# First version of the fused four-layer conditional residual kernel: host-side layouts, per-batch channel matrices built on chip, low-rank time mixing, and hand-written semaphores across five engines

A Trainium2 kernel in raw Bass, reviewed for correctness before it was run.

## The reference

~~~python
import numpy as np
import jax
import jax.numpy as jnp
def _softmax(x, axis=-1):
    return jax.nn.softmax(x, axis=axis)
def _gelu(x):
    return jax.nn.gelu(x, approximate=True)
def _silu(x):
    return jax.nn.silu(x)
def _sigmoid(x):
    return jax.nn.sigmoid(x)
def _layernorm(x, axis=-1, eps=1e-05):
    m = jnp.mean(x, axis=axis, keepdims=True)
    v = jnp.var(x, axis=axis, keepdims=True)
    return (x - m) / jnp.sqrt(v + eps)
def _scatter_add(tgt, idx, src, axis=0):
    return tgt.at[idx].add(src)
def _segment_sum(src, seg, n):
    return jax.ops.segment_sum(src, seg, n)
kernel_name = 'mk_cond_resid_d4_seqx_r8_35803b'
def setup_inputs(seed: int=0):
    np.random.seed(seed)
    _w = jnp.asarray
    def _rec_inputs():
        import jax
        import jax.numpy as jnp
        _rk = jax.random.key(seed)
        x = -0.000125 + 0.9999 * jax.random.normal(jax.random.fold_in(_rk, 1), (32, 32, 256), jnp.float32)
        _lenS = 32 - jax.random.randint(jax.random.fold_in(_rk, 7), (32,), 0, max(1, 32 // 4) + 1, jnp.int32)
        _lenS2 = 32 - jax.random.randint(jax.random.fold_in(_rk, 8), (32,), 0, max(1, 32 // 4) + 1, jnp.int32)
        itok_B_0_7 = jax.random.randint(jax.random.fold_in(_rk, 11), (32,), 0, 8, jnp.int32)
        fside_8xS_0 = -0.00162727 + 0.0609077 * jax.random.normal(jax.random.fold_in(_rk, 12), (8, 32), jnp.float32)
        itok_B_0_3 = jax.random.randint(jax.random.fold_in(_rk, 13), (32,), 0, 4, jnp.int32)
        itok_B_1_198 = jax.random.randint(jax.random.fold_in(_rk, 14), (32,), 1, 199, jnp.int32)
        return (x, itok_B_0_7, fside_8xS_0, itok_B_0_3, itok_B_1_198)
    x, itok_B_0_7, fside_8xS_0, itok_B_0_3, itok_B_1_198 = _rec_inputs()
    def _L0_cond_setup():
        import jax, jax.numpy as jnp
        import numpy as np
        B, C, T = (64, 32, 256)
        D, N = (32, 8)
        key = jax.random.key(seed)
        k_x, k_s, k_w, k_b = jax.random.split(key, 4)
        scale = 1.0 / np.sqrt(C)
        x = jax.random.normal(k_x, (B, C, T), dtype=jnp.float32)
        subjects = jax.random.randint(k_s, (B,), 0, N, dtype=jnp.int64)
        weights = jax.random.normal(k_w, (N, C, D), dtype=jnp.float32) * scale
        bias = jax.random.normal(k_b, (N, D), dtype=jnp.float32) * scale
        return {'x': x, 'subjects': subjects, 'weights': weights, 'bias': bias}
    _L0_cond_all = _L0_cond_setup()
    _L0_cond_in = {k: v for k, v in _L0_cond_all.items() if k in ('weights',)}
    del _L0_cond_all
    def _L1_cond_setup():
        import jax, jax.numpy as jnp
        import numpy as np
        B, C, D, T, N_SUBJECTS = (128, 32, 32, 256, 8)
        key = jax.random.key(seed)
        kx, ks, kw = jax.random.split(key, 3)
        x = jax.random.normal(kx, (B, C, T), dtype=jnp.float32)
        subjects = jax.random.randint(ks, (B,), 0, N_SUBJECTS, dtype=jnp.int64)
        weights = jax.random.normal(kw, (N_SUBJECTS, C, D), dtype=jnp.float32) * (1.0 / C ** 0.5)
        return {'x': x, 'subjects': subjects, 'weights': weights}
    _L1_cond_all = _L1_cond_setup()
    _L1_cond_in = {k: v for k, v in _L1_cond_all.items() if k in ('weights',)}
    del _L1_cond_all
    def _L2_cond_setup():
        import jax, jax.numpy as jnp
        import numpy as np
        B, S, D_IN, D_OUT, R, E = (8, 256, 256, 256, 16, 4)
        key = jax.random.key(seed)
        ks = jax.random.split(key, 7)
        x = jax.random.normal(ks[0], (B, S, D_IN), dtype=jnp.float32)
        W_base = jax.random.normal(ks[1], (D_OUT, D_IN), dtype=jnp.float32) * 0.02
        Wt = jax.random.normal(ks[2], (D_IN, D_IN), dtype=jnp.float32) * 0.02
        A = jax.random.normal(ks[3], (E, R, D_IN), dtype=jnp.float32) * 0.02
        B_w = jax.random.normal(ks[4], (E, D_OUT, R), dtype=jnp.float32) * 0.02
        Wp = jax.random.normal(ks[5], (D_OUT, D_OUT), dtype=jnp.float32) * 0.02
        scaling = jnp.ones((E,), dtype=jnp.float32)
        adapter_idx = jax.random.randint(ks[6], (B,), 0, E)
        return {'x': x, 'W_base': W_base, 'Wt': Wt, 'A': A, 'B_w': B_w, 'Wp': Wp, 'scaling': scaling, 'adapter_idx': adapter_idx}
    _L2_cond_all = _L2_cond_setup()
    _L2_cond_in = {k: v for k, v in _L2_cond_all.items() if k in ('W_base', 'Wt', 'A', 'B_w', 'Wp', 'scaling')}
    del _L2_cond_all
    def _L3_cond_setup():
        import jax, jax.numpy as jnp
        import numpy as np
        B, C, T = (128, 32, 256)
        S, D = (200, 32)
        key = jax.random.key(seed)
        k1, k2, k3 = jax.random.split(key, 3)
        x = jax.random.normal(k1, (B, C, T), dtype=jnp.float32)
        conditions = jax.random.randint(k2, (B,), 0, S, dtype=jnp.int64)
        weights = jax.random.normal(k3, (S, C, D), dtype=jnp.float32) / jnp.sqrt(jnp.float32(C))
        return {'x': x, 'conditions': conditions, 'weights': weights}
    _L3_cond_all = _L3_cond_setup()
    _L3_cond_in = {k: v for k, v in _L3_cond_all.items() if k in ('weights',)}
    del _L3_cond_all
    return {'x': x, 'itok_B_0_7': itok_B_0_7, 'fside_8xS_0': fside_8xS_0, 'itok_B_0_3': itok_B_0_3, 'itok_B_1_198': itok_B_1_198, 'L0_cond_weights': _L0_cond_in['weights'], 'L1_cond_weights': _L1_cond_in['weights'], 'L2_cond_W_base': _L2_cond_in['W_base'], 'L2_cond_Wt': _L2_cond_in['Wt'], 'L2_cond_A': _L2_cond_in['A'], 'L2_cond_B_w': _L2_cond_in['B_w'], 'L2_cond_Wp': _L2_cond_in['Wp'], 'L2_cond_scaling': _L2_cond_in['scaling'], 'L3_cond_weights': _L3_cond_in['weights']}
def reference(x, itok_B_0_7, fside_8xS_0, itok_B_0_3, itok_B_1_198, L0_cond_weights, L1_cond_weights, L2_cond_W_base, L2_cond_Wt, L2_cond_A, L2_cond_B_w, L2_cond_Wp, L2_cond_scaling, L3_cond_weights):
    import jax
    import jax.numpy as jnp
    def _L0_cond_ref(x, subjects, weights, bias):
        import jax, jax.numpy as jnp
        import numpy as np
        B, C, T = (64, 32, 256)
        D, N = (32, 8)
        w = weights[subjects]
        b = bias[subjects]
        out = jnp.einsum('bct,bcd->bdt', x, w)
        out = out + b[:, :, None]
        return out
    def _L1_cond_ref(x, subjects, weights):
        import jax, jax.numpy as jnp
        import numpy as np
        B, C, D, T, N_SUBJECTS = (128, 32, 32, 256, 8)
        w = weights[subjects]
        out = jnp.einsum('bct,bcd->bdt', x, w)
        return out
    def _L2_cond_ref(x, W_base, Wt, A, B_w, Wp, scaling, adapter_idx):
        import jax, jax.numpy as jnp
        import numpy as np
        B, S, D_IN, D_OUT, R, E = (8, 256, 256, 256, 16, 4)
        base = jnp.einsum('bsi,oi->bso', x, W_base)
        h = jnp.einsum('bsi,ji->bsj', x, Wt)
        Ab = A[adapter_idx]
        Bb = B_w[adapter_idx]
        sc = scaling[adapter_idx]
        z = jnp.einsum('bsj,brj->bsr', h, Ab)
        l = jnp.einsum('bsr,bor->bso', z, Bb)
        lora_out = jnp.einsum('bso,po->bsp', l, Wp) * sc[:, None, None]
        return base + lora_out
    def _L3_cond_ref(x, conditions, weights):
        import jax, jax.numpy as jnp
        import numpy as np
        B, C, T = (128, 32, 256)
        S, D = (200, 32)
        w = weights[conditions]
        return jnp.einsum('bct,bcd->bdt', x, w)
    x = x + _L0_cond_ref(x, itok_B_0_7, L0_cond_weights, fside_8xS_0)
    x = x + _L1_cond_ref(x, itok_B_0_7, L1_cond_weights)
    x = x + _L2_cond_ref(x, L2_cond_W_base, L2_cond_Wt, L2_cond_A, L2_cond_B_w, L2_cond_Wp, L2_cond_scaling, itok_B_0_3)
    x = x + _L3_cond_ref(x, itok_B_1_198, L3_cond_weights)
    return x
_drawn_inputs = setup_inputs
def setup_inputs(seed=0):
    import zlib
    import numpy as np
    out = dict(_drawn_inputs(seed))
    spreads = {'L2_cond_scaling': (1.0, 0.6)}
    factors = {'L2_cond_Wt': 8.0, 'L2_cond_A': 8.0, 'L2_cond_B_w': 8.0, 'L2_cond_Wp': 8.0}
    for name, (base, spread) in spreads.items():
        noise = np.random.default_rng([zlib.crc32(name.encode()), seed]).standard_normal(out[name].shape)
        drawn = base * np.exp(spread * noise) if base else spread * noise
        out[name] = jnp.asarray(drawn.astype(out[name].dtype))
    for name, factor in factors.items():
        out[name] = (out[name] * factor).astype(out[name].dtype)
    return out
~~~

## The kernel

A first version; none has passed the check yet.

The kernel uses the fact that L0, L1 and L3 mix channels while L2 mixes time. It folds the three channel layers into one 32×32 matrix and one bias vector per batch element. Subject weights are selected by a one-hot matmul and condition weights by an indirect gather, and both are regrouped by 32×32 vector transposes. Four batch elements are packed block-diagonally per matmul, and the result is multiplied by (I + W_base^T) plus a masked low-rank term accumulated in the same PSUM bank. Named semaphores and eight hand-assigned PSUM banks let the engines overlap.

~~~python
import concourse.bass as bass
from concourse import mybir
from contextlib import ExitStack
B, C, T = 32, 32, 256
SUBJECTS, CONDITIONS = 8, 200
EXPERTS, RANK = 4, 16
P = 128
J = P // C
G = B // J
KC = T // P
ER = EXPERTS * RANK
R4 = P // B
C8 = C // R4
SROWS = SUBJECTS * R4
QW = C + R4
SW = 2 * C8 * C + C
def cond_resid(nc, idx_col, idx_row, subj, const, ab, wtp, x, wb, w3, out):
    fp32, i32 = mybir.dt.float32, mybir.dt.int32
    ALU = mybir.AluOpType
    with ExitStack() as ctx:
        def sb(name, shape, dt=fp32):
            return ctx.enter_context(nc.sbuf_tensor(name, shape, dt))
        def sem(name):
            return ctx.enter_context(nc.semaphore(name))
        cond_col = sb("cond_col", [P, 2], i32)
        cond_rows = sb("cond_rows", [P, 1], i32)
        rows_sb = sb("rows_sb", [P, 2 * B], i32)
        subj_sb = sb("subj_sb", [SROWS + R4, SW + P])
        const_sb = sb("const_sb", [P, 3 + C + P])
        ab_sb = sb("ab_sb", [P, KC, 2, ER])
        wtp_sb = sb("wtp_sb", [P, 2, KC, T])
        x_sb = sb("x_sb", [P, G, T])
        m_sb = sb("m_sb", [P, KC, T])
        subject_of, expert_of, scale_of = (const_sb[:, i:i + 1] for i in range(3))
        eye_c = const_sb[:, 3:3 + C]
        eye_p = const_sb[:, 3 + C:3 + C + P]
        table = subj_sb[:, 0:SW]
        onehot = subj_sb[:, SW:SW + P]
        w3_rows = sb("w3_rows", [P, C8 * C])
        l3raw = sb("l3raw", [P, G, C])
        l3 = sb("l3", [P, G, C])
        l10 = sb("l10", [P, G, SW // C * R4])
        qt = sb("qt", [P, G, QW])
        bd = sb("bd", [P, G, P])
        ql3 = sb("ql3", [P, G, C])
        ones = sb("ones", [P, P])
        cb = sb("cb", [P, G, J, C])
        x2t = sb("x2t", [P, G, KC, P])
        gt = sb("gt", [P, KC, ER])
        h = sb("h", [ER, T])
        mask = sb("mask", [ER, B])
        z = sb("z", [ER, G * P])
        y = sb("y", [P, G, T])
        bank = [ctx.enter_context(nc.psum_tensor(f"bank{i}", [P, 512], fp32)) for i in range(8)]
        sel_ps = bank[0][:, 0:2 * C8 * C]
        selb_ps = bank[1][:, 0:C]
        qt_ps = bank[1][:, C:C + G * QW].rearrange("p (g c) -> p g c", g=G)
        gt_ps = bank[2][:, 0:KC * ER].rearrange("p (k n) -> p k n", k=KC)
        h_ps = bank[2][0:ER, T:2 * T]
        p_ps = bank[3][:, 0:G * C].rearrange("p (g d) -> p g d", g=G)
        c_ps = [bank[4], bank[5]]
        a_ps = [bank[6], bank[7], bank[0], bank[1]]
        z_ps = [bank[4], bank[5]]
        y_ps = [bank[2], bank[3], bank[6], bank[7], bank[0], bank[1]]
        cond_loaded, rows_loaded, subj_loaded, const_loaded = map(sem, ("cond_l", "rows_l", "subj_l", "const_l"))
        ab_loaded, wt_loaded, wp_loaded, wb_loaded, w3_loaded = map(sem, ("ab_l", "wt_l", "wp_l", "wb_l", "w3_l"))
        x_loaded = [sem(f"x_l{i}") for i in range(2)]
        stored = sem("stored")
        ones_done, bd_cleared, cond_rows_done = sem("ones_done"), sem("bd_cleared"), sem("cond_rows_done")
        onehot_done, sel_done, l10_done = sem("onehot_done"), sem("sel_done"), sem("l10_done")
        qt_mm, qt_done, l3raw_done, l3_done = sem("qt_mm"), sem("qt_done"), sem("l3raw_done"), sem("l3_done")
        p_mm, bd_act, bd_dve, ql3_done = sem("p_mm"), sem("bd_act"), sem("bd_dve"), sem("ql3_done")
        c_mm, c_done = sem("c_mm"), sem("c_done")
        gh_mm, gh_done, m_done, mask_done = sem("gh_mm"), sem("gh_done"), sem("m_done"), sem("mask_done")
        a_mm, x2t_done, z_mm, z_done = sem("a_mm"), sem("x2t_done"), sem("z_mm"), sem("z_done")
        y_mm, y_act, y_dve = sem("y_mm"), sem("y_act"), sem("y_dve")
        block = ctx.enter_context(nc.Block())
        HALF = G // 2
        @block.sync
        def _(sp):
            sp.dma_start(cond_col[:, :], idx_col).then_inc(cond_loaded, 16)
            sp.dma_start(rows_sb[:, :], idx_row.partition_broadcast(P)).then_inc(rows_loaded, 16)
            sp.dma_start(const_sb[:, :], const).then_inc(const_loaded, 16)
            sp.dma_start(wtp_sb[:, 0], wtp[:, 0]).then_inc(wt_loaded, 16)
            sp.dma_start(x_sb[:, 0:HALF], x[:, 0:HALF]).then_inc(x_loaded[0], 16)
            sp.dma_start(x_sb[:, HALF:G], x[:, HALF:G]).then_inc(x_loaded[1], 16)
            for n in range(G // 2):
                sp.wait_ge(y_act, n + 1)
                sp.wait_ge(y_dve, n + 1)
                sp.dma_start(out[:, 2 * n:2 * n + 2], y[:, 2 * n:2 * n + 2]).then_inc(stored, 16)
            sp.wait_ge(stored, 16 * (G // 2))
        @block.gpsimd
        def _(pool):
            nc.gpsimd.memset(ones[:, :], 1.0).then_inc(ones_done, 1)
            nc.gpsimd.memset(bd[:, :, :], 0.0).then_inc(bd_cleared, 1)
            pool.wait_ge(cond_loaded, 16)
            nc.gpsimd.tensor_scalar(cond_rows[:, :], cond_col[:, 0:1], float(R4), cond_col[:, 1:2],
                                    ALU.mult, ALU.add).then_inc(cond_rows_done, 1)
            pool.wait_ge(cond_rows_done, 1)
            pool.indirect_dma_start(w3_rows[:, :], None, w3,
                                    bass.IndirectOffsetOnAxis(ap=cond_rows[:, :], axis=0)).then_inc(w3_loaded, 16)
            pool.wait_ge(wb_loaded, 16)
            pool.wait_ge(const_loaded, 16)
            for k in range(KC):
                diag = m_sb[:, k, k * P:(k + 1) * P]
                nc.gpsimd.tensor_tensor(diag, diag, eye_p, ALU.add).then_inc(m_done, 1)
        @block.scalar
        def _(act):
            act.dma_start(subj_sb[:, :], subj).then_inc(subj_loaded, 16)
            act.dma_start(ab_sb[:, :, :, :], ab).then_inc(ab_loaded, 16)
            act.dma_start(wtp_sb[:, 1], wtp[:, 1]).then_inc(wp_loaded, 16)
            act.dma_start(m_sb[:, :, :], wb).then_inc(wb_loaded, 16)
            act.wait_ge(qt_mm, 1)
            nc.scalar.copy(qt[:, :, :], qt_ps).then_inc(qt_done, 1)
            act.wait_ge(gh_mm, 1)
            nc.scalar.copy(gt[:, :, :], gt_ps)
            nc.scalar.copy(h[:, :], h_ps).then_inc(gh_done, 1)
            act.wait_ge(p_mm, 1)
            act.wait_ge(bd_cleared, 1)
            for j in range(J // 2, J):
                q = slice(C * j, C * j + C)
                last = nc.scalar.copy(bd[q, :, q], p_ps[q])
            last.then_inc(bd_act, 1)
            for n in range(2):
                act.wait_ge(c_mm, n + 1)
                nc.scalar.copy(cb[:, :, 2 * n:2 * n + 2, :].rearrange("p g j d -> p j g d"),
                               c_ps[n][:, :].rearrange("p (j g d) -> p j g d", j=2, g=G)).then_inc(c_done, 1)
            for g in range(0, G, 2):
                act.wait_ge(y_mm, g + 1)
                nc.scalar.copy(y[:, g, :], y_ps[g % len(y_ps)][:, 0:T]).then_inc(y_act, 1)
        @block.vector
        def _(dve):
            dve.wait_ge(rows_loaded, 16)
            dve.wait_ge(subj_loaded, 16)
            dve.wait_ge(const_loaded, 16)
            pattern = onehot[0:SROWS, :].rearrange("p (b r) -> p b r", r=R4)
            nc.vector.scalar_tensor_tensor(
                out=pattern, in0=rows_sb[0:SROWS, 0:B].unsqueeze(2).broadcast_to([SROWS, B, R4]),
                scalar=subject_of[0:SROWS, :], in1=pattern, op0=ALU.is_equal, op1=ALU.mult).then_inc(onehot_done, 1)
            nc.vector.tensor_scalar(mask[:, :], rows_sb[0:ER, B:2 * B], expert_of[0:ER, :], scale_of[0:ER, :],
                                    ALU.is_equal, ALU.mult).then_inc(mask_done, 1)
            dve.wait_ge(sel_done, 1)
            blocks = l10[:, :, :].rearrange("p g (a b) -> p a g b", b=R4)
            nc.vector.transpose(blocks[:, 0:2 * C8], sel_ps.rearrange("p (a g b) -> p a g b", g=G, b=R4))
            nc.vector.transpose(blocks[:, 2 * C8:], selb_ps.rearrange("p (a g b) -> p a g b", g=G, b=R4)).then_inc(l10_done, 1)
            dve.wait_ge(w3_loaded, 16)
            nc.vector.transpose(l3raw[:, :, :].rearrange("p g (a b) -> p a g b", b=R4),
                                w3_rows[:, :].rearrange("p (a g b) -> p a g b", g=G, b=R4)).then_inc(l3raw_done, 1)
            dve.wait_ge(l3raw_done, 1)
            nc.vector.tensor_tensor(l3[:, :, :], l3raw[:, :, :], eye_c.unsqueeze(1).broadcast_to([P, G, C]),
                                    ALU.add).then_inc(l3_done, 1)
            dve.wait_ge(l3_done, 1)
            dve.wait_ge(qt_done, 1)
            nc.vector.tensor_tensor(ql3[:, :, :], l3[:, :, :], qt[:, :, C:C + 1].broadcast_to([P, G, C]),
                                    ALU.mult).then_inc(ql3_done, 1)
            dve.wait_ge(p_mm, 1)
            dve.wait_ge(bd_cleared, 1)
            for j in range(J // 2):
                q = slice(C * j, C * j + C)
                last = nc.vector.tensor_copy(bd[q, :, q], p_ps[q])
            last.then_inc(bd_dve, 1)
            dve.wait_ge(c_done, 2)
            for n in range(G // 2):
                dve.wait_ge(a_mm, n + 1)
                pair = slice(2 * n, 2 * n + 2)
                bias = cb[:, pair].rearrange("p g j d -> p g (j d)").unsqueeze(2).broadcast_to([P, 2, KC, P])
                nc.vector.tensor_tensor(x2t[:, pair], a_ps[n][:, :].rearrange("p (g k n) -> p g k n", g=2, k=KC),
                                        bias, ALU.add).then_inc(x2t_done, 1)
            for n in range(2):
                dve.wait_ge(z_mm, n + 1)
                dve.wait_ge(mask_done, 1)
                half = slice(HALF * P * n, HALF * P * (n + 1))
                nc.vector.tensor_tensor(
                    z[:, half].rearrange("p (b d) -> p b d", d=C),
                    z_ps[n][0:ER, :].rearrange("p (b d) -> p b d", d=C),
                    mask[:, B // 2 * n:B // 2 * (n + 1)].unsqueeze(2).broadcast_to([ER, B // 2, C]),
                    ALU.mult).then_inc(z_done, 1)
            for g in range(1, G, 2):
                dve.wait_ge(y_mm, g + 1)
                nc.vector.tensor_copy(y[:, g, :], y_ps[g % len(y_ps)][:, 0:T]).then_inc(y_dve, 1)
        @block.tensor
        def _(pe):
            mm = nc.tensor.matmul
            pe.wait_ge(onehot_done, 1)
            mm(sel_ps, onehot, table[:, 0:2 * C8 * C], start=True, stop=True)
            mm(selb_ps, onehot, table[:, 2 * C8 * C:SW], start=True, stop=True).then_inc(sel_done, 1)
            pe.wait_ge(l10_done, 1)
            for g in range(G):
                for j in range(J):
                    q = slice(C * j, C * j + C)
                    last = mm(qt_ps[q, g, :], l10[q, g, 0:C], l10[q, g, C:C + QW],
                              start=True, stop=True, tile_position=(C * j, C * j))
            last.then_inc(qt_mm, 1)
            pe.wait_ge(ab_loaded, 16)
            pe.wait_ge(wt_loaded, 16)
            for k in range(KC):
                for c in range(KC):
                    mm(gt_ps[:, k, :], wtp_sb[:, 0, c, k * P:(k + 1) * P], ab_sb[:, c, 0, :],
                       start=(c == 0), stop=(c == KC - 1))
            pe.wait_ge(wp_loaded, 16)
            for c in range(KC):
                last = mm(h_ps, ab_sb[:, c, 1, :], wtp_sb[:, 1, c, :], start=(c == 0), stop=(c == KC - 1))
            last.then_inc(gh_mm, 1)
            pe.wait_ge(qt_done, 1)
            pe.wait_ge(l3_done, 1)
            for g in range(G):
                for j in range(J):
                    q = slice(C * j, C * j + C)
                    last = mm(p_ps[q, g, :], qt[q, g, 0:C], l3[q, g, :], start=True, stop=True,
                              tile_position=(C * j, C * j))
            last.then_inc(p_mm, 1)
            pe.wait_ge(ones_done, 1)
            pe.wait_ge(ql3_done, 1)
            for j in range(J):
                q = slice(C * j, C * j + C)
                last = mm(c_ps[j // 2][:, (j % 2) * G * C:(j % 2 + 1) * G * C], ones[q, :],
                          ql3[q, :, :], start=True, stop=True, tile_position=(C * j, 0))
                if j % 2:
                    last.then_inc(c_mm, 1)
            pe.wait_ge(bd_act, 1)
            pe.wait_ge(bd_dve, 1)
            for n in range(G // 2):
                if n % 2 == 0:
                    pe.wait_ge(x_loaded[n // 2], 16)
                for g in range(2 * n, 2 * n + 2):
                    for k in range(KC):
                        at = ((g % 2) * KC + k) * P
                        last = mm(a_ps[n][:, at:at + P], x_sb[:, g, k * P:(k + 1) * P], bd[:, g, :],
                                  start=True, stop=True)
                last.then_inc(a_mm, 1)
            pe.wait_ge(gh_done, 1)
            for n in range(2):
                pe.wait_ge(x2t_done, G // 4 * (n + 1))
                for k in range(KC):
                    last = mm(z_ps[n][0:ER, :], gt[:, k, :], x2t[:, HALF * n:HALF * (n + 1), k, :],
                              start=(k == 0), stop=(k == KC - 1))
                last.then_inc(z_mm, 1)
            pe.wait_ge(m_done, KC)
            for g in range(G):
                if g >= len(y_ps):
                    pe.wait_ge(y_dve if g % 2 else y_act, (g - len(y_ps)) // 2 + 1)
                acc = y_ps[g % len(y_ps)][:, 0:T]
                for k in range(KC):
                    mm(acc, x2t[:, g, k, :], m_sb[:, k, :], start=(k == 0), stop=False)
                if g % HALF == 0:
                    pe.wait_ge(z_done, g // HALF + 1)
                mm(acc, z[:, P * g:P * (g + 1)], h[:, :], start=False, stop=True).then_inc(y_mm, 1)
def kernel(**inputs):
    import numpy as _np
    import concourse.bacc as _bacc
    from concourse import mybir as _mybir
    from concourse.bass_utils import run_bass_kernel_spmd as _run
    a = {k: _np.asarray(v) for k, v in inputs.items()}
    f32 = a["x"].dtype
    w0 = a["L0_cond_weights"].reshape(SUBJECTS, C8, R4, C).transpose(0, 2, 1, 3).reshape(SROWS, C8 * C)
    w1 = a["L1_cond_weights"].reshape(SUBJECTS, C, C8, R4).transpose(0, 3, 2, 1).reshape(SROWS, C8 * C)
    bias = _np.repeat(a["fside_8xS_0"], R4, axis=0)
    eye = _np.eye(C, dtype=f32).reshape(C8, R4, C).transpose(1, 0, 2).reshape(R4, C8 * C)
    table = _np.concatenate([_np.concatenate([w1, w0, bias], 1),
                             _np.concatenate([eye, eye, _np.zeros((R4, C), f32)], 1)], 0)
    pattern = _np.tile(_np.eye(R4, dtype=f32), (SUBJECTS + 1, B))
    part = _np.arange(P)
    scale = _np.tile(_np.repeat(a["L2_cond_scaling"], RANK), P // ER)[:, None]
    const = _np.concatenate([(part // R4)[:, None].astype(f32), (part % ER // RANK)[:, None].astype(f32), scale,
                             _np.tile(_np.eye(C, dtype=f32), (J, 1)), _np.eye(P, dtype=f32)], 1)
    def by_partition(m):
        return m.reshape(KC, P, -1).transpose(1, 0, 2)
    def jg(idx):
        return idx.reshape(G, J).T.reshape(B)
    cond = jg(a["itok_B_1_198"])
    arrays = {
        "idx_col": _np.stack([_np.repeat(cond, R4), (part % R4).astype(cond.dtype)], 1),
        "idx_row": _np.concatenate([jg(a["itok_B_0_7"]), a["itok_B_0_3"]]),
        "subj": _np.concatenate([table, pattern], 1),
        "const": const,
        "ab": _np.stack([by_partition(a["L2_cond_A"].reshape(ER, T).T),
                         by_partition(a["L2_cond_B_w"].transpose(1, 0, 2).reshape(T, ER))], 2),
        "wtp": _np.stack([by_partition(a["L2_cond_Wt"]), by_partition(a["L2_cond_Wp"].T)], 1),
        "x": a["x"].reshape(G, J, C, T).transpose(1, 2, 0, 3).reshape(P, G, T),
        "wb": by_partition(a["L2_cond_W_base"].T),
        "w3": a["L3_cond_weights"].transpose(0, 2, 1).reshape(CONDITIONS, C8, R4, C)
              .transpose(0, 2, 1, 3).reshape(CONDITIONS * R4, C8 * C),
    }
    arrays = {f"in_{k}": _np.ascontiguousarray(v) for k, v in arrays.items()}
    nc = _bacc.Bacc("TRN2", target_bir_lowering=False, num_devices=1)
    args = [nc.dram_tensor(k, v.shape, _mybir.dt.from_np(v.dtype), kind="ExternalInput").ap()
            for k, v in arrays.items()]
    out = nc.dram_tensor("out_y", (P, G, T), _mybir.dt.from_np(f32), kind="ExternalOutput").ap()
    cond_resid(nc, *args, out)
    r = _run(nc, [arrays], core_ids=[0])
    y = r.results[0]["out_y"]
    return y.reshape(J, C, G, T).transpose(2, 0, 1, 3).reshape(B, C, T)
~~~

## The check

The check is the build for the chip, then a run in the instruction-level simulator with its race detector on. The run must end, and the outputs must be finite and agree with the reference within bounds. The ways it can end:

A. it passes
B. a data race: two accesses to the same memory (SBUF, PSUM or DRAM) that nothing orders, a PSUM bank conflict among them
C. a semaphore race: a wait that different increments can meet, or an increment or clear that is not ordered with a wait and can change what the wait sees
D. deadlock or hang: instructions wait on each other for ever, whether the build finds the cycle, the simulator stops, or the run times out
E. NaN or inf turns up in an output or on the way
F. wrong values: finite, but they differ from the reference by more than the check allows
G. a read of memory that was never written or still holds another tile's data, or an access out of bounds
H. the build refuses the kernel: no space, an operand or instruction that the hardware rules do not allow, or a check of the builder such as low-precision accumulation
I. the chip stops the program with an error

## The review, before the run

**Algebra and layout.** Batch is `g*J+j`. `x` has partition `j*32+c`, and `jg` reorders indices to `j*G+g`, so `sel_ps` row `j*32+g*4+r` matches.
- After the block transpose, `l10[j*32+c, g, a*4+r]` holds (I+W1)[c,d] in columns 0:32, (I+W0)^T in 32:64 and the bias in 64:68.
- `qt` is then Q^T for Q=(I+W0)(I+W1), and its column `C` is the bias after L1. `p_ps` is Q(I+W3).
- `gt` = Wt^T A^T and `h` = B^T Wp^T, as the reference needs.
- `mask` uses natural batch order, matching z's (g, j, d) columns. The final reshape inverts the `x` layout.
- Gather rows reach at most 198·4+3 = 795, below 800.

Numerics are fp32 throughout, and indices are small enough to be exact.

**PSUM reuse.**
- Bank 0: `sel_ps` is read before `l10_done`. `a_ps[2]` is read before `x2t_done` reaches 4, which precedes y at g=4.
- Bank 1: `selb_ps` is covered by `l10_done`, `qt_ps` by `qt_done`, and `a_ps[3]` by `x2t_done`.
- Bank 2: `gt_ps` and `h_ps` are covered by `gh_done`. For g=6, `wait_ge(y_act, 1)` covers g=0.
- Bank 3: `bd_act` and `bd_dve` cover `p_ps`. For g=7, `wait_ge(y_dve, 1)` covers g=1.
- Banks 4 and 5: z overwrites c only after `x2t_done` reaches 2. The vector engine reaches that only past `wait_ge(c_done, 2)`.
- Banks 6 and 7: covered by `x2t_done`.

Groups sharing a bank are closed before the next `start=True`. Clearing written-bits therefore loses no partial sum.

**Counts.** `c_mm` is 2, `c_done` 2, `a_mm` 4, `x2t_done` 4 (waits at 2 and 4), `z_mm` and `z_done` 2, `m_done` 2, `y_mm` 8, `y_act` and `y_dve` 4 each. `stored` is waited for only at its total of 64, so mixed DMA completions cannot satisfy it early. Each load has its own semaphore.

**Deadlock.** The chain is onehot, sel, l10, qt, gh, p, c, bd, a, x2t, z, y. The `a` matmuls do not wait for `x2t_done`, and `c` does not wait for `bd`. No cycle was found.

**Same-engine hazards.** `l3raw_done`, `l3_done`, `mask_done` and `cond_rows_done` guard each read of a result from the same engine. Increments on the last of several copies rely on in-order completion.

**Uninitialised reads.** `bd` is cleared before the block copies. All 68 columns of `l10` are written. Only partitions 0:64 of `z_ps` are read. `m_sb` is consumed after `m_done`.

**Doubtful places.**
1. Least trust goes to the `c_ps` matmuls: `tile_position=(C * j, 0)` with `c_ps[j // 2]`. j=0 and j=1 occupy different row tiles, and each writes 256 columns on all four quadrants of bank 4. Nothing separates them, and j=2,3 do the same in bank 5. The Trainium skill's "PSUM — Partial Sum Buffer" page says such row-tile writes to one bank and quadrant collide. Whether the simulator treats two matmuls of one in-order engine this way is uncertain. Their columns are disjoint, so serial execution gives the right data.
2. Scalar and vector engines read bank 3 concurrently, on quadrants 2–3 and 0–1. By the same page different quadrants are safe. A detector keyed on whole banks would object.
3. Builder acceptance is open in three spots: `transpose` with [P, a, g, b] patterns, 3-D moving operands against flat outputs (`ql3[q, :, :]`, `x2t[:, ..., k, :]`), and an int32 pointer scalar on GpSimd's `tensor_scalar`. The Trainium skill's "DVE: scalar operands, raw-bit mode, write accounting and state across instructions" page supports int32 pointer scalars on the Vector engine, not explicitly on GpSimd. Element counts agree everywhere.
4. The qt and p matmuls use row tile j with column tile j, so each row tile stays in its own quadrant.

The arithmetic and the semaphore graph hold. The remaining risk is bank-conflict modelling and builder rules.

Chances: A 0.47, B 0.27, C 0.01, D 0.02, E 0.02, F 0.05, G 0.03, H 0.12, I 0.01.

Forecast: A

## The result

The version failed with a data race.

~~~text
PsumBankConflict: PSUM bank conflict (core 0): PE WRITE(bank4) and the earlier PE WRITE(bank4) both use PSUM bank 4, partitions 0-31, and nothing orders them: the earlier instruction is PE instruction #73 and engine PE is only synchronized with PE instructions through #34. PSUM collision: two Tensor Engine matmuls from different row tiles (stationary operands at SBUF partitions 0 and 32, tiling mode 32x128) write the same PSUM bank quadrant (partitions 0-127 and 0-127) without ordering. The PE array runs different row tiles of one tiling mode concurrently; on trn2 this is NRT error 1004 (PSUM_COLLISION) at 4 or more fp32 columns per matmul and silently wrong sums at 1-2 columns. Order the two with a semaphore wait, or put them on different banks. (neuron-cc's scheduler fences such pairs, in a pass concourse does not run; Tile serializes the accesses to each PSUM bank.)
Prior Instruction I-239 :  PE Matmult wait:S[ql3_done]>=1 out=[dt.float32@bank4_set:[[512, 128], [1, 256]]] in=[dt.float32@ql3_set:[[256, 32], [1, 256]], dt.float32@ones_set:[[128, 32], [1, 128]]] start_tensor_calc=True stop_tensor_calc=True tile_size=(32, 128) tile_position=(0, 0) 
Current Instruction I-240 :  PE Matmult out=[dt.float32@bank4_set+256:[[512, 128], [1, 256]]] in=[dt.float32@ql3_set+8192:[[256, 32], [1, 256]], dt.float32@ones_set+4096:[[128, 32], [1, 128]]] start_tensor_calc=True stop_tensor_calc=True tile_size=(32, 128) tile_position=(32, 0)  update:S[c_mm]++1
~~~

## The repair

A later version passed the same check. Against the failing version:

~~~diff
--- before.py
+++ after.py
@@ -58,10 +58,10 @@
         gt_ps = bank[2][:, 0:KC * ER].rearrange("p (k n) -> p k n", k=KC)
         h_ps = bank[2][0:ER, T:2 * T]
         p_ps = bank[3][:, 0:G * C].rearrange("p (g d) -> p g d", g=G)
-        c_ps = [bank[4], bank[5]]
-        a_ps = [bank[6], bank[7], bank[0], bank[1]]
+        c_ps = [bank[4 + j][:, 0:G * C] for j in range(J)]
+        a_ps = [bank[0], bank[1], bank[2], bank[3]]
         z_ps = [bank[4], bank[5]]
-        y_ps = [bank[2], bank[3], bank[6], bank[7], bank[0], bank[1]]
+        y_ps = [bank[6], bank[7], bank[0], bank[1], bank[2], bank[3]]
         cond_loaded, rows_loaded, subj_loaded, const_loaded = map(sem, ("cond_l", "rows_l", "subj_l", "const_l"))
         ab_loaded, wt_loaded, wp_loaded, wb_loaded, w3_loaded = map(sem, ("ab_l", "wt_l", "wp_l", "wb_l", "w3_l"))
         x_loaded = [sem(f"x_l{i}") for i in range(2)]
@@ -121,10 +121,9 @@
                 q = slice(C * j, C * j + C)
                 last = nc.scalar.copy(bd[q, :, q], p_ps[q])
             last.then_inc(bd_act, 1)
-            for n in range(2):
-                act.wait_ge(c_mm, n + 1)
-                nc.scalar.copy(cb[:, :, 2 * n:2 * n + 2, :].rearrange("p g j d -> p j g d"),
-                               c_ps[n][:, :].rearrange("p (j g d) -> p j g d", j=2, g=G)).then_inc(c_done, 1)
+            for j in range(J):
+                act.wait_ge(c_mm, j + 1)
+                nc.scalar.copy(cb[:, :, j, :], c_ps[j].rearrange("p (g d) -> p g d", g=G)).then_inc(c_done, 1)
             for g in range(0, G, 2):
                 act.wait_ge(y_mm, g + 1)
                 nc.scalar.copy(y[:, g, :], y_ps[g % len(y_ps)][:, 0:T]).then_inc(y_act, 1)
@@ -159,7 +158,7 @@
                 q = slice(C * j, C * j + C)
                 last = nc.vector.tensor_copy(bd[q, :, q], p_ps[q])
             last.then_inc(bd_dve, 1)
-            dve.wait_ge(c_done, 2)
+            dve.wait_ge(c_done, J)
             for n in range(G // 2):
                 dve.wait_ge(a_mm, n + 1)
                 pair = slice(2 * n, 2 * n + 2)
@@ -213,12 +212,11 @@
             pe.wait_ge(ql3_done, 1)
             for j in range(J):
                 q = slice(C * j, C * j + C)
-                last = mm(c_ps[j // 2][:, (j % 2) * G * C:(j % 2 + 1) * G * C], ones[q, :],
-                          ql3[q, :, :], start=True, stop=True, tile_position=(C * j, 0))
-                if j % 2:
-                    last.then_inc(c_mm, 1)
+                mm(c_ps[j], ones[q, :], ql3[q, :, :], start=True, stop=True,
+                   tile_position=(C * j, 0)).then_inc(c_mm, 1)
             pe.wait_ge(bd_act, 1)
             pe.wait_ge(bd_dve, 1)
+            pe.wait_ge(gh_done, 1)
             for n in range(G // 2):
                 if n % 2 == 0:
                     pe.wait_ge(x_loaded[n // 2], 16)
@@ -228,7 +226,7 @@
                         last = mm(a_ps[n][:, at:at + P], x_sb[:, g, k * P:(k + 1) * P], bd[:, g, :],
                                   start=True, stop=True)
                 last.then_inc(a_mm, 1)
-            pe.wait_ge(gh_done, 1)
+            pe.wait_ge(c_done, J)
             for n in range(2):
                 pe.wait_ge(x2t_done, G // 4 * (n + 1))
                 for k in range(KC):
~~~

## Which parts matter

Each of these was run through the same check:

- the repair without its part at lines 231 to 231 (from `pe.wait_ge(gh_done, 1)`) of the failing version: passed the check
- only the part of the repair at lines 61 to 64 (from `c_ps = [bank[4], bank[5]]`) of the failing version: was refused by the build ("AssertionError: tensor_copy free size mismatch: AP[0] has 512 elements per partition, AP[1] has 256 elements per partition /   line 289, in kernel: cond_resid(nc, *args, out) /   line 107, in cond_resid: @block.scalar")
- only the part of the repair at lines 124 to 127 (from `for n in range(2):`) of the failing version: was refused by the build ("AssertionError: tensor_copy free size mismatch: AP[0] has 256 elements per partition, AP[1] has 512 elements per partition /   line 288, in kernel: cond_resid(nc, *args, out) /   line 107, in cond_resid: @block.scalar")
- the repair without its part at lines 61 to 64 (from `c_ps = [bank[4], bank[5]]`) of the failing version: was refused by the build ("AssertionError: tensor_copy free size mismatch: AP[0] has 256 elements per partition, AP[1] has 512 elements per partition /   line 287, in kernel: cond_resid(nc, *args, out) /   line 107, in cond_resid: @block.scalar")
- the repair without its part at lines 124 to 127 (from `for n in range(2):`) of the failing version: was refused by the build ("AssertionError: tensor_copy free size mismatch: AP[0] has 512 elements per partition, AP[1] has 256 elements per partition /   line 288, in kernel: cond_resid(nc, *args, out) /   line 107, in cond_resid: @block.scalar")
- the repair without its part at lines 162 to 162 (from `dve.wait_ge(c_done, 2)`) of the failing version: failed with a data race ("RaceCondition: Single-core race (core 0) / READ(cb) without proper synchronization with prior op WRITE(cb) which is Activation instruction #12, but this READ is only synchronized with Activation instructions through #11. / Prior Instruction I-105 : ACT TensorCopy wait:S[c_mm]>=3 out=[dt.float32@cb_set+64:[[1024, 128], [128, 8], [1, 32]]] in=[dt.float32@bank6_set:[[512, 128], [1, 256]]]  update:S[c_done]++1")

## Why

The fault is in the loop that sums the bias over channels. Each trip multiplies a 32-partition slice of `ones` by the same slice of `ql3`, with `tile_position=(C * j, 0)`. The output is `c_ps[j // 2][:, (j % 2) * G * C:(j % 2 + 1) * G * C]`. With `c_ps = [bank[4], bank[5]]`, trips j=0 and j=1 both write bank 4: columns 0–255 from row tile 0, columns 256–511 from row tile 32. Each output spans all 128 partitions, so the two writes share every quadrant of the bank. No wait stands between them.

The message's numbers fit. PE matmuls before the loop are 2 for the selection, 32 for `qt_ps`, 4 for `gt_ps`, 2 for `h_ps` and 32 for `p_ps`, which makes 72. Instruction #73 is therefore j=0. The prior instruction carries the `ql3_done` wait and writes at offset 0. The current one writes at `bank4_set+256`, reads `ones_set+4096` (32 rows of 128) and increments `c_mm`, so it is j=1.

"Through #34" is the last `qt_ps` matmul (2 + 32). The `qt_done`, `l3_done` and `ql3_done` waits reach no further into PE's past than `qt_mm`. Program order is not counted as order between different row tiles, so #73 is unordered with its successor. Trips j=2 and j=3 have the same form in bank 5, but the run stopped at the first pair.

The earlier tiled loops escape. They use `tile_position=(C * j, C * j)`, so row tile j writes only quadrant j.

The cure is `c_ps = [bank[4 + j][:, 0:G * C] for j in range(J)]` with the rewritten matmul loop. Each row tile gets its own bank, 4 to 7. The array may still run the four matmuls together, but no two share a bank. This removes the collision and does not merely quiet the checker.

The other changes follow from it:
- The scalar loop must evacuate four 256-column banks. Changing only the bank list or only this loop, or leaving either one out, gave a shape refusal at build. Those runs show the two belong together and say nothing more about the race.
- `dve.wait_ge(c_done, J)` is needed because `c_done` now counts to four. Leaving it at 2 raced on `cb`. Counting four DMA starts, one `qt` copy, two `gt`/`h` copies and two `bd` copies, the `cb` copies are ACT #10 to #13. A wait of 2 covers #11, and #12 is j=2.
- `a_ps` moves to banks 0–3 because the bias sums now hold 6 and 7, and `y_ps` is reordered to begin with 6 and 7. Neither was run apart from the `c_ps` line.
- `pe.wait_ge(c_done, J)` before the z matmuls is not needed. The repair without it passed, since the `x2t_done` waits already imply the vector engine's wait on `c_done`.

The earlier `pe.wait_ge(gh_done, 1)` guards `gt_ps` and `h_ps` in bank 2, which `a_ps[2]` now overwrites. It may be redundant, because `bd_act` comes from scalar copies issued after the `gt` and `h` copies. Leaving it out was not run.

The tool's other remedy, a semaphore wait between two matmuls sharing a bank, keeps the old bank map. It was not run.

## On a chip

Probably: the Trainium skill's "PSUM — Partial Sum Buffer" page reports, as measured on trn2, that two Tensor Engine writes from different row tiles of one tiling mode into one bank and quadrant raise error 1004 at four or more fp32 columns per matmul. These matmuls write 256 columns each. No chip run of this kernel is shown, so whether the two would overlap in time here is not measured.

## The review in hindsight

The review named the cause exactly and chose another letter. Doubtful place 1 gave the two row tiles, bank 4, all four quadrants and "Nothing separates them", and cited the page that calls this a collision.

It then let the place go with "Whether the simulator treats two matmuls of one in-order engine this way is uncertain. Their columns are disjoint, so serial execution gives the right data." That assumes serial execution, which is the very thing row tiling gives up. Disjoint columns do not help either, because the collision goes by bank and quadrant. The cited rule already covered two writes from one engine, so being the same engine was no defence. The check lists a PSUM bank conflict under B. With no wait in the loop, no line of code closed the suspicion, yet B received 0.27.

Its reasoning on the diagonal tiles in point 4 was right. The concurrent bank-3 reads in point 2 are unchanged in the repair, which passed, as are the operand forms in point 3.

## What to carry to other kernels

When matmuls use different row tiles of one tiling mode, list bank and partition range for each output, and for any two from different row tiles that share a quadrant of one bank look for a wait or an explicit drain before the later one that covers the earlier matmul. Program order on the Tensor Engine and disjoint columns do not count. When a repair splits one buffer over more banks, recount every semaphore that its evacuation increments: a wait left at the old total raced here. Recheck who held the banks newly taken as well.
